# A change to a kernel

A Trainium2 kernel in raw Bass. Each change is traced through the code before it is run; then its result is given, and at the end why.

## The inputs

The reference program's inputs, by name, type and shape:

~~~text
x: float32 [16, 128, 256]
ctx_512: float32 [16, 128, 64]
L0_xattn_Wq: float32 [256, 256]
L0_xattn_Wkv_expand: float32 [512, 64]
L0_xattn_Wout: float32 [256, 256]
L0_ffn_gate_w: float32 [256, 32]
L0_ffn_w_gate: float32 [32, 256, 96]
L0_ffn_w_up: float32 [32, 256, 96]
L0_ffn_w_down: float32 [32, 96, 256]
~~~

## The kernel

This version passes the check below. Parts that the changes do not touch are left out, as marked.

~~~python
from contextlib import ExitStack
import concourse.bass as bass
from concourse import mybir
F32 = mybir.dt.float32
BF16 = mybir.dt.bfloat16
I32 = mybir.dt.int32
ALU = mybir.AluOpType
ACT = mybir.ActivationFunctionType
ET = mybir.EngineType
AX_X = mybir.AxisListType.X
P = 128
NB, D = 16, 256
NH, HD = 16, 16
SEG, DIL = 64, 2
GR = SEG // DIL
NG = P // GR
PAIRS = D // 32
LAT = 64
NE, INTER, TOPK = 32, 96, 8
# ... lines 20 to 42 left out
class Steps:
    def __init__(self, sem, names):
        self.sem, self.names = sem, names.split()
    def at(self, tile, name):
        return len(self.names) * tile + self.names.index(name) + 1
def there(tile):
    return not isinstance(tile, int) or tile >= 0
ROOT = "veps half shift seed n1 n2 n3 z c1 c2 c3 c4"
def first_token(g):
    return SEG * (g // DIL) + g % DIL
def build(nc, x, ctx_in, wq, wkv, wout, gate_w, w_gate, w_up, w_down, out):
    stack = ExitStack()
    with stack:
        def sb(name, shape, dt=F32):
            return stack.enter_context(nc.sbuf_tensor(name, shape, dt))
        def sem(name):
            return stack.enter_context(nc.semaphore(name))
        xg = [nc.dram_tensor(f"queues{h}", (XG_ROWS, XW), F32).ap() for h in range(PARTS)]
        yg = [nc.dram_tensor(f"results{h}", (Y_ROWS, D), F32).ap() for h in range(PARTS)]
        bank = [stack.enter_context(nc.psum_tensor(f"bank{i}", [P, 512], F32)) for i in range(8)]
        pA, pC, pX, pO, pW = bank[0], bank[1], bank[2], bank[3], bank[4]
# ... lines 64 to 66 left out
        x1 = sb("x1", [P, 2, D])
# ... lines 68 to 72 left out
        gw = sb("gw", [P, 2, NE])
        wqT = sb("wqT", [P, 2, D])
        woT = sb("woT", [P, 2, D])
        wkvT = sb("wkvT", [P, 2 * D])
        ident = sb("ident", [P, P])
        identb = sb("identb", [P, P], BF16)
        causal = sb("causal", [P, P], BF16)
        before = sb("before", [P, P], BF16)
        onesb = sb("onesb", [P, P], BF16)
        ones32 = sb("ones32", [P, NE])
        own = sb("own", [P, D])
        qmask = sb("qmask", [P, 2])
# ... lines 85 to 106 left out
        cT = sb("cT", [P, P])
        kP = sb("kP", [P, 2, 2, 4, P])
        vX = sb("vX", [P, 2, PAIRS, 4, HD])
        xT = sb("xT", [P, 2, 2, P])
        qS = sb("qS", [P, 2, 2, P])
# ... lines 112 to 116 left out
        rX = sb("rX", [P, NH, HD])
        rT = sb("rT", [P, 2, P])
        oT = sb("oT", [P, 2, P])
        yB = sb("yB", [P, D])
# ... lines 121 to 125 left out
        pickb = sb("pickb", [P, NE], BF16)
        seen = sb("seen", [P, NE], BF16)
# ... lines 128 to 132 left out
        posg = sb("posg", [P, NE])
# ... lines 134 to 165 left out
        tab_g = sb("tab_g", [1, PARTS, TAB + 2 * LEAD], I32)
        tab_w = sb("tab_w", [1, PARTS, TAB + 2 * LEAD], I32)
        tab_x = sb("tab_x", [1, PARTS, TAB + 2 * LEAD], I32)
        tab_d = sb("tab_d", [1, PARTS, TAB], I32)
        tab_p = sb("tab_p", [1, PARTS, NE], I32)
        tab_n = sb("tab_n", [1, PARTS], I32)
        tab_t = sb("tab_t", [1, PARTS], I32)
        tab_f = sb("tab_f", [1, 2, TAB])
        shift_y = sb("shift_y", [P, PARTS, NE])
        xt = sb("xt", [P, UN, XW])
        xtT = sb("xtT", [P, 2, 2, P])
        th = sb("th", [P, 2, INTER])
        tg = sb("tg", [P, 2, INTER])
        hg = sb("hg", [P, 2, INTER])
        hT = sb("hT", [INTER, 2, P])
        wcol = sb("wcol", [P, UN])
        ys = sb("ys", [P, UN, D])
        fin = sb("fin", [P, 2, D])
        x_in = [sem("x_in0"), sem("x_in1")]
        ctx_loaded = sem("ctx_loaded")
        small_loaded = sem("small_loaded")
# ... lines 187 to 203 stand in the diff
        peF = [{n: sem(f"peF{h}_{n}") for n in ("xT", "gu", "hT", "y")} for h in range(PARTS)]
        actF = [{n: sem(f"actF{h}_{n}") for n in ("xT", "th")} for h in range(PARTS)]
        dveF = [{n: sem(f"dveF{h}_{n}") for n in ("w", "tg", "hg", "hT", "y")} for h in range(PARTS)]
        drained = sem("drained")
        xt_free = sem("xt_free")
        poolY = Steps(sem("poolY"), "slot row eqs sum16 sum8 sum4 sum2 sum1 idx")
        dveC = Steps(sem("dveC"), f"s0 a0 s1 a1 {ROOT} y0 y1")
        scattered = [sem(f"scattered{k}") for k in range(2)]
        idle_zero = sem("idle_zero")
        pad_zero = [sem(f"pad_zero{h}") for h in range(PARTS)]
        tail_zero = [sem(f"tail_zero{h}") for h in range(PARTS)]
        results_in = [sem(f"results_in{h}") for h in range(PARTS)]
        xt_in = [[sem(f"xt_in{h}_{k}") for k in range(UN)] for h in range(PARTS)]
        y_out = [[sem(f"y_out{h}_{k}") for k in range(UN // 2)] for h in range(PARTS)]
        added = [sem(f"added{b}") for b in range(NB)]
        stored = [sem(f"stored{k}") for k in range(2)]
        gate_v = w_gate.rearrange("e (p k) i -> p e (k i)", k=2)
        up_v = w_up.rearrange("e (p k) i -> p e (k i)", k=2)
        down_v = w_down.rearrange("e i d -> i e d")
        wgu_v = wgu[:, :].rearrange("p (e g k) -> p e g k", e=NE, g=2)
        block = stack.enter_context(nc.Block())
        def three_stages(eng, step, tables):
            def at(k, par):
                if isinstance(k, int):
                    step(*(t if 0 <= t < NB else None for t in (k, k - 1, k - 2)), par)
                else:
                    step(k, k - 1, k - 2, par)
# ... lines 231 to 251 left out
        def _(sp):
# ... lines 253 to 277 left out
            for h in range(PARTS):
# ... lines 279 to 293 left out
                for t, row in zip((2, 3, 4, 5), rows_of(UN)):
                    if t >= UN:
                        sp.wait_ge(peF[h]["xT"], t - UN + 1)
# ... lines 297 to 300 left out
                with sp.Fori(0, rounds) as j:
                    rows = rows_of(j * UN + 2 * UN)
                    for u in range(UN):
                        t = j * UN + u
                        turned, written = sp.snap(t + 3), sp.snap(t + 1)
                        sp.wait_ge(peF[h]["xT"], turned)
# ... lines 307 to 323 left out
        def _(pool):
# ... lines 325 to 334 left out
            put(pool.memset, ident[:, :], 0.0)
            put(pool.memset, causal[:, :], 0.0)
            put(pool.memset, onesb[:, :], 1.0)
            put(pool.memset, ones32[:, :], 1.0)
            put(pool.memset, qmask[:, :], float(HD) ** -0.5)
# ... lines 340 to 344 left out
            put(pool.memset, seen[:, :], 0.0)
            for tab in (tab_g, tab_w, tab_x):
                put(pool.memset, tab[:, :, :], 0)
            for m in (ident,):
# ... lines 349 to 351 left out
            for g in range(NG):
                rows = slice(GR * g, GR * (g + 1))
                put(pool.memset, own_v[rows, :, g % DIL, :], 1.0)
                for k, most in ((0, HD - 1), (1, -HD)):
                    put(pool.affine_select, out=qmask[rows, k:k + 1], in_=qmask[rows, k:k + 1],
# ... lines 357 to 361 left out
                put(pool.affine_select, out=before[rows, :].rearrange("p (a b i) -> p a b i", a=2, b=2),
                                       in_=onesb[rows, :].rearrange("p (a b i) -> p a b i", a=2, b=2),
                                       compare_op=ALU.is_gt, fill=0.0, base=-first_token(g),
                                       pattern=[[SEG, 2], [1, 2], [DIL, GR]], channel_multiplier=-DIL)
            put(pool.affine_select, out=upto[:, :], in_=onesb[0:NE, 0:NE], compare_op=ALU.is_ge, fill=0.0,
                                   base=0, pattern=[[1, NE]], channel_multiplier=-1)
            put(pool.affine_select, out=under[:, :], in_=onesb[0:NE, 0:NE], compare_op=ALU.is_gt, fill=0.0,
# ... lines 369 to 374 left out
            put(pool.tensor_copy, identb[:, :], ident[:, :])
# ... lines 376 to 381 left out
            def mask_x(a, par):
# ... lines 383 to 386 left out
                if there(a - 2):
                    pool.wait_ge(peA.sem, peA.at(a - 2, "o"))
                pool.tensor_tensor(gm[:, par, :], xs[:, bass.ds(a, 1), :].rearrange("p a d -> p (a d)"),
                                   own[:, :], ALU.mult).then_inc(poolA.sem, 1)
                pool.tensor_copy(ct[:, par, 0:LAT], cs[:, bass.ds(a, 1), :].rearrange("p a d -> p (a d)")
                                 ).then_inc(poolA.sem, 1)
            def step(a, b, r, par):
                if a is not None and not (isinstance(a, int) and a == NB - 1):
                    mask_x(a + 1, 1 - par)
                if r is not None:
                    h = part[0]
                    pool.wait_ge(dveR.sem, dveR.at(r, "idx"))
                    pool.tensor_copy(xs[:, bass.ds(r, 1), :].rearrange("p r d -> p (r d)"), x2[:, par, 0:D]
                                     ).then_inc(kept, 1)
                    for k in range(TOPK):
                        pool.indirect_dma_start(
                            xg[h], bass.IndirectOffsetOnAxis(ap=xidx[:, par, k:k + 1], axis=0),
                            x2[:, par, :], None,
                            bounds_check=last_row, oob_is_err=False).then_inc(scattered[par], 16)
# ... lines 406 to 413 left out
            for h in range(PARTS):
                for b in range(START[h], START[h + 1]):
# ... lines 416 to 418 left out
                    pool.tensor_tensor(slz[:, 1, :], slz[:, 0, :], shift_y[:, h, :], ALU.add).then_inc(s, 1)
                    pool.wait_ge(s, poolY.at(b, "row"))
                    pool.tensor_tensor(eqsY[:, :, :], slz[:, 1, :].unsqueeze(1).to_broadcast([P, TOPK, NE]),
                                       eq[:, b, :, :], ALU.mult).then_inc(s, 1)
                    for n in (16, 8, 4, 2, 1):
                        pool.wait_ge(s, poolY.at(b, {16: "eqs", 8: "sum16", 4: "sum8", 2: "sum4", 1: "sum2"}[n]))
                        pool.tensor_tensor(eqsY[:, :, 0:n], eqsY[:, :, 0:n], eqsY[:, :, n:2 * n], ALU.add
                                           ).then_inc(s, 1)
                    pool.wait_ge(s, poolY.at(b, "sum1"))
                    pool.tensor_scalar(yidx[:, b, :], eqsY[:, :, 0], zrow[:, 0:1], None, ALU.add).then_inc(s, 1)
                    pool.wait_ge(s, poolY.at(b, "idx"))
            for h in range(PARTS):
                pool.wait_ge(kept, START[h + 1])
                pool.wait_ge(results_in[h], 16)
                for k in range(TOPK):
                    for b in range(START[h], START[h + 1]):
                        if k:
                            pool.wait_ge(added[b], 16 * k)
                        pool.indirect_dma_start(
                            xs[:, b, :], None, yg[h],
                            bass.IndirectOffsetOnAxis(ap=yidx[:, b, k:k + 1], axis=0),
                            bounds_check=Y_ROWS - 1, oob_is_err=True, compute_op=ALU.add
                        ).then_inc(added[b], 16)
        @block.tensor
        def _(pe):
            pe.wait_ge(consts, N_CONST)
            pe.wait_ge(small_loaded, 16 * 4)
            for m in range(2):
                for kk in range(2):
                    pe.transpose(bank[4][:, (kk * 2 + m) * P:(kk * 2 + m + 1) * P],
                                 pr[:, 0, :, :].rearrange("p a b -> p (a b)")[:, m * D + kk * P:m * D + kk * P + P],
                                 ident[:, :])
                    ins = pe.transpose(bank[5][:, (kk * 2 + m) * P:(kk * 2 + m + 1) * P],
                                 pr[:, 1, :, :].rearrange("p a b -> p (a b)")[:, m * D + kk * P:m * D + kk * P + P],
                                 ident[:, :])
            for m in range(4):
                ins = pe.transpose(bank[6][0:LAT, m * P:(m + 1) * P],
                                   prT[:, 0, :, :].rearrange("p a b -> p (a b)")[:, m * LAT:(m + 1) * LAT],
                                   ident[:, :])
            ins.then_inc(wt_ps, 1)
            pe.wait_ge(wt_sb, 3)
            def scores(b, g, par):
                m = g // 2
                pe.matmul(pS[g % 2][:, :], identb[:, :],
                          causal[:, :].unsqueeze(1).to_broadcast([P, 4, P]),
                          start=True, stop=False)
                pe.matmul(pS[g % 2][:, :], qS[:, g % 2, m, :], kP[:, par, m, :, :],
                          start=False, stop=True).then_inc(peB.sem, 1)
            def turn_probs(b, g, bank_read):
                pe.wait_ge(actB.sem, actB.at(b, f"e{g}"))
                if bank_read is not None:
                    pe.wait_ge(*bank_read)
                for q in range(4):
                    ins = pe.transpose(pT[g % 2][:, q * P:(q + 1) * P], pr[:, g % 2, q, :], ident[:, :])
                ins.then_inc(peB.sem, 1)
            def values(b, g, par):
                pe.wait_ge(actB.sem, actB.at(b, f"T{g}"))
                m, s = g // 2, g % 2
                for q in range(4):
                    ins = pe.matmul(pO[32 * q:32 * q + 32, m * P:(m + 1) * P],
                                    vX[:, par, 4 * m + q, 2 * s:2 * s + 2, :].rearrange("p a c -> p (a c)"),
                                    prT[:, s, q, :], start=(s == 0), stop=(s == 1),
                                    tile_position=(0, 32 * q))
                ins.then_inc(peB.sem, 1)
# ... lines 483 to 497 stand in the diff
                    pe.transpose(pC[:, 0:P], ct[:, par, :], ident[:, :]).then_inc(peA.sem, 1)
                    for j in range(PAIRS):
                        for g in range(NG):
                            blk32 = gT[GR * g:GR * (g + 1), j * 32:(j + 1) * 32]
                            ins = pe.matmul(pA[GR * g:GR * (g + 1), D + j * 32:D + (j + 1) * 32], blk32, blk32,
# ... lines 503 to 514 stand in the diff
                        pe.matmul(pC[:, m * P:(m + 1) * P], wkvT[:, m * P:(m + 1) * P], cT[:, :],
                                  start=True, stop=True)
# ... lines 517 to 533 stand in the diff
                            ins = pe.matmul(pA[GR * g:GR * (g + 1), j * 32:(j + 1) * 32],
                                            eAT[GR * g:GR * (g + 1), j, :],
                                            gm[GR * g:GR * (g + 1), par, j * 32:(j + 1) * 32],
# ... lines 537 to 562 stand in the diff
                    pe.wait_ge(dveB.sem, dveB.at(b, "rX"))
                    for m in range(2):
# ... lines 565 to 581 stand in the diff
                pe.matmul(pW[:, 0:NE], onesb[:, :], seen[:, :], start=True, stop=True)
                pe.matmul(pW[0:NE, NE:NE + 1], seen[:, :], onesb[:, 0:1], start=True, stop=True
                          ).then_inc(peH.sem, 1)
                pe.wait_ge(dveH.sem, dveH.at(h, "earlier"))
                pe.matmul(pW[0:NE, NE + 1:NE + 2], upto[:, :], nblkb[:, :], start=True, stop=True)
                pe.matmul(pW[:, 64:64 + NE], onesb[0:NE, :], nund[:, :], start=True, stop=True)
                pe.matmul(pW[0:1, 96:96 + NE], took[:, :], ident[0:NE, 0:NE], start=True, stop=True)
                pe.matmul(pW[0:1, 130:131], nblkb[:, :], onesb[0:NE, 0:1], start=True, stop=True
                          ).then_inc(peH.sem, 1)
                pe.wait_ge(dveH.sem, dveH.at(h, "n"))
                pe.matmul(pW[0:1, 160:160 + TAB], onesb[0:NE, 0:1], past[:, :], start=True, stop=True)
                pe.matmul(pW[0:1, 300:300 + TAB], skipb[:, :], past[:, :], start=True, stop=True
                          ).then_inc(peH.sem, 1)
                pe.wait_ge(dveH.sem, dveH.at(h, "tx"))
            three_stages(pe, step, tables)
            pe.wait_ge(experts_loaded, 16 * 3 * (NE // 8))
            for h in range(PARTS):
                rounds = pe.value_load(tab_n[0:1, h:h + 1], min_val=1, max_val=MAXB // UN)
                def block_T(t, u, j):
                    s = u % UN
                    pe.wait_ge(xt_in[h][s], 16 * (j + (u // UN + 1)))
                    if there(t - 2):
                        pe.wait_ge(actF[h]["xT"], t - 1)
                    for kk in range(2):
                        ins = pe.transpose(bank[u % 2][:, kk * P:(kk + 1) * P],
                                           xt[:, s, kk:D:2], ident[:, :])
                    ins.then_inc(peF[h]["xT"], 1)
                def gu(t, u, e):
                    pe.wait_ge(actF[h]["xT"], t + 1)
                    if there(t - 2):
                        pe.wait_ge(dveF[h]["hg"], t - 1)
                    for kk in range(2):
                        ins = pe.matmul(bank[2 + u % 2][:, 0:2 * INTER].rearrange("p (g i) -> p g i", g=2),
                                        xtT[:, u % 2, kk, :],
                                        wgu[:, bass.ds(e, 4 * INTER)].rearrange(
                                            "p (g k i) -> p g k i", g=2, k=2)[:, :, kk, :],
                                        start=(kk == 0), stop=(kk == 1))
                    ins.then_inc(peF[h]["gu"], 1)
                def turn_h(t, u):
                    pe.wait_ge(dveF[h]["hg"], t + 1)
                    pe.transpose(bank[4 + u % 2][0:INTER, 0:P], hg[:, u % 2, :], ident[:, :]
# ... lines 623 to 642 left out
        def _(act):
            act.dma_start(pr[:, 0, :, :].rearrange("p a b -> p (a b)").rearrange("p (m d) -> p m d", m=2),
                          wq.rearrange("(m p) d -> p m d", p=P)).then_inc(small_loaded, 16)
            act.dma_start(pr[:, 1, :, :].rearrange("p a b -> p (a b)").rearrange("p (m d) -> p m d", m=2),
                          wout.rearrange("(m p) d -> p m d", p=P)).then_inc(small_loaded, 16)
            act.dma_start(prT[:, 0, 0:2, :].rearrange("p a b -> p (a b)").rearrange("p (m l) -> p m l", m=4),
                          wkv.rearrange("(m p) l -> p m l", p=P)).then_inc(small_loaded, 16)
            act.dma_start(gw[:, :, :], gate_w.rearrange("(k p) e -> p k e", p=P)).then_inc(small_loaded, 16)
            act.wait_ge(consts, N_CONST)
            act.wait_ge(wt_ps, 1)
            act.copy(wqT[:, :, :].rearrange("p a b -> p (a b)"), bank[4][:, :]).then_inc(wt_sb, 1)
            act.copy(woT[:, :, :].rearrange("p a b -> p (a b)"), bank[5][:, :]).then_inc(wt_sb, 1)
            act.copy(wkvT[0:LAT, :], bank[6][0:LAT, :]).then_inc(wt_sb, 1)
            def exps(b, g):
                act.wait_ge(dveB.sem, dveB.at(b, f"m{g}"))
                for q in range(4):
                    hd = 8 * (g // 2) + 2 * q + g % 2
                    ins = act.activation(pr[:, g % 2, q, :], pS[g % 2][:, q * P:(q + 1) * P], ACT.Exp,
                                         bias=nmax[:, 4 * g + q:4 * g + q + 1], accum_out=den[:, hd:hd + 1])
                ins.then_inc(actB.sem, 1)
            def probs_T(b, g):
                act.wait_ge(peB.sem, peB.at(b, f"T{g}"))
                act.copy(prT[:, g % 2, :, :].rearrange("p a b -> p (a b)"), pT[g % 2][:, :]).then_inc(actB.sem, 1)
            def flat2(t):
# ... lines 667 to 690 stand in the diff
                        rows = slice(32 * q, 32 * q + 32)
                        act.copy(kP[rows, par, :, q, :], pC[rows, 0:D].rearrange("p (m k) -> p m k", m=2))
# ... lines 693 to 713 stand in the diff
                    act.wait_ge(dveH.sem, dveH.at(PARTS - 1, "tx"))
                rounds = act.value_load(tab_n[0:1, h:h + 1], min_val=1, max_val=MAXB // UN)
                def block_T(t, u):
                    act.wait_ge(peF[h]["xT"], t + 1)
                    if there(t - 2):
                        act.wait_ge(peF[h]["gu"], t - 1)
                    act.copy(xtT[:, u % 2, :, :].rearrange("p a b -> p (a b)"), bank[u % 2][:, 0:D]
                             ).then_inc(actF[h]["xT"], 1)
                def tanh(t, u):
                    act.wait_ge(peF[h]["gu"], t + 1)
                    if there(t - 2):
                        act.wait_ge(dveF[h]["tg"], t - 1)
                    act.activation(th[:, u % 2, :], bank[2 + u % 2][:, 0:INTER], ACT.Tanh, scale=0.5
                                   ).then_inc(actF[h]["th"], 1)
                for t in range(3):
                    block_T(t, t)
                for t in range(2):
                    tanh(t, t)
                with act.Fori(0, rounds) as j:
                    for u in range(UN):
# ... lines 734 to 737 left out
        def _(dve):
# ... lines 739 to 741 left out
            def stats(steps, t, names, i, src):
                dve.bn_stats(st6[:, i, :], src).then_inc(steps.sem, 1)
                dve.wait_ge(steps.sem, steps.at(t, names[0]))
                hold()
                dve.bn_aggr(mv[:, i, :], st6[:, i, :]).then_inc(steps.sem, 1)
            def root(steps, t, i0, i1):
# ... lines 748 to 751 left out
                dve.tensor_scalar(ve[:, n], var, EPS, None, ALU.add).then_inc(s, 1)
                dve.tensor_scalar(nh[:, n], var, EPS, -0.5, ALU.add, ALU.mult).then_inc(s, 1)
# ... lines 754 to 756 left out
                dve.tensor_scalar(ry[:, n].bitcast(I32), half[:, n], -1.0, MAGIC, ALU.mult, ALU.add).then_inc(s, 1)
                after("seed")
                dve.tensor_tensor(rt[:, n], ry[:, n], nh[:, n], ALU.mult).then_inc(s, 1)
                after("n1")
                dve.tensor_tensor(rt[:, n], rt[:, n], ry[:, n], ALU.mult).then_inc(s, 1)
                after("n2")
                dve.scalar_tensor_tensor(ry[:, n], rt[:, n], 1.5, ry[:, n], ALU.add, ALU.mult).then_inc(s, 1)
                after("n3")
                dve.tensor_scalar(rz[:, n], ry[:, n], 1.5, None, ALU.mult).then_inc(s, 1)
                dve.tensor_tensor(rt[:, n], ry[:, n], nh[:, n], ALU.mult).then_inc(s, 1)
                after("c1")
                dve.tensor_tensor(rt[:, n], rt[:, n], ry[:, n], ALU.mult).then_inc(s, 1)
                after("c2")
                dve.scalar_tensor_tensor(rt[:, n], rt[:, n], 5.0 / 3.0, rt[:, n], ALU.add, ALU.mult).then_inc(s, 1)
                after("c3")
                dve.scalar_tensor_tensor(rz[:, n], rt[:, n], 1.25, rz[:, n], ALU.add, ALU.mult).then_inc(s, 1)
                after("c4")
            def scaled(dst, src, i):
                return dve.tensor_scalar(dst, src, mv[:, i, 0:1], rz[:, i:i + 1], ALU.subtract, ALU.mult)
            def xrow(t):
                return xs[:, bass.ds(t, 1), 0:D].rearrange("p t d -> p (t d)")
            def flat2(t):
                return t[:, :, :].rearrange("p a b -> p (a b)")
            def maxes(b, g):
                dve.wait_ge(peB.sem, peB.at(b, f"S{g}"))
                dve.tensor_reduce(nmax[:, 4 * g:4 * g + 4],
                                  pS[g % 2][:, :].rearrange("p (h k) -> p h k", h=4),
                                  AX_X, ALU.max, negate=True).then_inc(dveB.sem, 1)
            def turn_x(a, par):
                dve.wait_ge(poolA.sem, poolA.at(a, "gm"))
                dve.transpose(gT[:, :], gm[:, par, :]).then_inc(dveA.sem, 1)
            def step(a, b, r, par):
                if a is not None:
                    A, s = (lambda name: dveA.at(a, name)), dveA.sem
                if b is not None:
# ... lines 792 to 801 stand in the diff
                    dve.tensor_reduce(mA[:, :], scr, AX_X, ALU.max).then_inc(s, 1)
# ... lines 803 to 810 stand in the diff
                    dve.wait_ge(s, A("sum"))
# ... lines 812 to 819 stand in the diff
                                      pA[:, 0:D].rearrange("p (j c) -> p j c", j=PAIRS),
                                      rA[:, :].unsqueeze(2).to_broadcast([P, PAIRS, 32]), ALU.mult).then_inc(s, 1)
                    dve.wait_ge(s, A("scale"))
# ... lines 823 to 830 stand in the diff
                        dve.wait_ge(dveB.sem, dveB.at(r, "aggr"))
                    if a is not None:
                        dve.wait_ge(s, A("aggr"))
                    root(dveN, k, 0 if a is not None else 1, 2 if r is not None else 1)
                    if a is not None:
                        scaled(x1[:, par, :], oA[:, :], 0).then_inc(dveN.sem, 1 if r is not None else 2)
                    if r is not None:
                        if there(r - 2):
                            dve.wait_ge(scattered[par], 16 * TOPK // 2 * (r - par))
                            dve.wait_ge(kept, r - 1)
                        scaled(x2[:, par, 0:D], yB[:, :], 1).then_inc(dveN.sem, 1 if a is not None else 2)
                if a is not None and not (isinstance(a, int) and a == NB - 1):
                    turn_x(a + 1, 1 - par)
                if b is not None:
                    dve.wait_ge(actB.sem, actB.at(b, "e3"))
# ... lines 846 to 854 stand in the diff
                    dve.wait_ge(t, R("clamp"))
                    hold()
                    dve.max(m8[:, :], lc[:, :]).then_inc(t, 1)
                    dve.wait_ge(t, R("m8"))
                    hold()
                    dve.match_replace(lr[:, :], m8[:, :], lc[:, :], 1.0).then_inc(t, 1)
                    dve.wait_ge(t, R("mr"))
                    dve.tensor_scalar(pick[:, :], lr[:, :], 0.5, None, ALU.is_gt).then_inc(t, 1)
                    dve.tensor_scalar(pickb[:, :], lr[:, :], 0.5, None, ALU.is_gt).then_inc(t, 1)
                    dve.wait_ge(t, R("pick"))
                    dve.tensor_tensor_scan(rk[:, :], ones32[:, :], pick[:, :], 0.0, ALU.mult, ALU.add).then_inc(t, 1)
                    dve.wait_ge(t, R("rk"))
                    dve.tensor_tensor(rk[:, :], rk[:, :], pick[:, :], ALU.mult).then_inc(t, 1)
                    dve.wait_ge(actR.sem, actR.at(r, "e"))
                    dve.scalar_tensor_tensor(ew[:, :], er[:, :], 1.0, pick[:, :], ALU.mult, ALU.mult,
# ... lines 870 to 881 stand in the diff
                    dve.tensor_tensor(posg[:, :], pos, earlier[:, :], ALU.add).then_inc(t, 1)
                    dve.wait_ge(t, R("posg"))
                    dve.tensor_scalar(fits[:, :], posg[:, :], float(CAP), None, ALU.is_lt).then_inc(t, 1)
                    dve.wait_ge(t, R("fits"))
                    dve.tensor_tensor(rank[:, :], rk[:, :], fits[:, :], ALU.mult).then_inc(t, 1)
                    dve.scalar_tensor_tensor(x2[:, par, D:XW],
                                             ew[:, :], ri[:, 0:1], fits[:, :], ALU.mult, ALU.mult).then_inc(t, 1)
                    dve.tensor_tensor(seen[:, :], seen[:, :], pickb[:, :], ALU.add).then_inc(t, 1)
                    dve.wait_ge(t, R("rank"))
                    dve.tensor_tensor(eqr, rank[:, :].unsqueeze(1).to_broadcast([P, TOPK, NE]), rankc[:, :, :],
                                      ALU.is_equal).then_inc(t, 1)
                    dve.wait_ge(t, R("eq"))
                    dve.scalar_tensor_tensor(eqs[:, :, :], sl.unsqueeze(1).to_broadcast([P, TOPK, NE]), -FAR,
                                             eqr, ALU.add, ALU.mult).then_inc(t, 1)
                    dve.wait_ge(t, R("eqs"))
                    dve.tensor_reduce(idf[:, :], eqs[:, :, :], AX_X, ALU.add).then_inc(t, 1)
                    dve.wait_ge(t, R("sum"))
                    dve.tensor_scalar(xidx[:, par, :], idf[:, :], FAR, None, ALU.add).then_inc(t, 1)
            turn_x(0, 0)
            def tables(h):
# ... lines 902 to 904 left out
                dve.tensor_scalar(room[:, :], gone[:, :], -1.0, float(CAP), ALU.mult, ALU.add).then_inc(s, 1)
# ... lines 906 to 910 left out
                dve.tensor_scalar(junk[:, :], blk128(QT), took[:, 0:1], 0.0, ALU.is_lt, ALU.add,
# ... lines 912 to 914 left out
                dve.tensor_scalar(skipb[:, :], nblk[:, :], -1.0, float(STRIDE // P), ALU.mult, ALU.add).then_inc(s, 1)
                dve.tensor_scalar(nund[:, :], under[:, :], nblk[:, 0:1], None, ALU.mult).then_inc(s, 1)
                dve.tensor_tensor(gone[:, :], gone[:, :], cnt, ALU.add).then_inc(s, 1)
                dve.tensor_tensor(earlier[:, :], earlier[:, :], pW[:, 0:NE], ALU.add).then_inc(s, 1)
                dve.memset(seen[:, :], 0.0).then_inc(s, 1)
# ... lines 920 to 923 left out
                dve.scalar_tensor_tensor(shift_y[:, h, :], pW[:, 64:64 + NE], float(P), eoff[:, :],
                                         ALU.mult, ALU.subtract).then_inc(s, 1)
                dve.tensor_tensor(tab_p[0:1, h, :], pW[0:1, 96:96 + NE], eoff[0:1, :], ALU.add).then_inc(s, 1)
                dve.tensor_scalar(tjunk[:, :], blk4(), pW[0:1, 130:131], 0.0, ALU.is_lt, ALU.add,
# ... lines 928 to 931 left out
                dve.tensor_scalar(tab_t[0:1, h:h + 1], tab_n[0:1, h:h + 1], -16.0 * UN, 16.0 * (MAXB + 1),
                                  ALU.mult, ALU.add).then_inc(s, 1)
# ... lines 934 to 936 left out
                dve.tensor_tensor(tab_f[0:1, 1, :], pW[0:1, 300:300 + TAB], blk[0:1, :], ALU.add).then_inc(s, 1)
                dve.wait_ge(s, H("fe"))
                for tab, first, times, plus in ((tab_g, LEAD, 4 * INTER, 0), (tab_w, LEAD, 1, D), (tab_d, 0, D, 0)):
                    dve.tensor_scalar(tab[0:1, h, first:first + TAB], tab_f[0:1, 0, :], float(times), float(plus),
                                      ALU.mult, ALU.add).then_inc(s, 1)
                dve.wait_ge(s, H("fx"))
                dve.tensor_scalar(tab_x[0:1, h, LEAD:LEAD + TAB], tab_f[0:1, 1, :], float(P), None, ALU.mult
# ... lines 944 to 949 left out
            for h in range(PARTS):
# ... lines 951 to 958 left out
                def gate(t, u):
                    if there(t - 2):
# ... lines 961 to 963 left out
                    dve.scalar_tensor_tensor(tg[:, u % 2, :], th[:, u % 2, :], 1.0, ps[:, 0:INTER], ALU.add, ALU.mult
                                             ).then_inc(dveF[h]["tg"], 1)
                    dve.wait_ge(dveF[h]["tg"], t + 1)
                    dve.tensor_tensor(hg[:, u % 2, :], tg[:, u % 2, :], ps[:, INTER:2 * INTER], ALU.mult
# ... lines 968 to 971 left out
                def y(t, u, j):
# ... lines 973 to 976 left out
                    dve.tensor_scalar(ys[:, u, :], bank[6 + u % 2][:, 0:D], wcol[:, u:u + 1], 0.5,
                                      ALU.mult, ALU.mult).then_inc(dveF[h]["y"], 1)
# ... lines 979 to 994 left out
                dve.wait_ge(peF[h]["xT"], rounds * UN + AHEAD)
# ... lines 996 to 1001 left out
            for c in range(NB // 2):
                for i in range(2):
                    dve.wait_ge(added[2 * c + i], 16 * TOPK)
                    stats(dveC, c, (f"s{i}",), i, xs[:, 2 * c + i, :])
# ... lines 1006 to 1027 left out
~~~

## The check

Each version is built for the chip and then run in the instruction-level simulator with its race detector on. The run must end, and the outputs must be finite and agree with the reference within bounds. A version can fail by a data race, a semaphore race, a deadlock, NaN or inf, wrong values, a read of memory that it has not written, or a refusal by the build. The simulator fills memory that was never written with NaN and refuses most reads of bytes that still belong to an earlier tile.

## Change 1, to the kernel above

~~~diff
--- before.py
+++ after.py
@@ -187,17 +187,18 @@
         experts_loaded = sem("experts_loaded")
         consts = sem("consts")
         wt_ps, wt_sb = sem("wt_ps"), sem("wt_sb")
-        peA = Steps(sem("peA"), "cT s kv o")
-        actA = Steps(sem("actA"), "cT e v")
+        peA = Steps(sem("peA"), "cT s kv o x1T q")
+        actA = Steps(sem("actA"), "cT e v q")
+        actX = Steps(sem("actX"), "xT")
         dveA = Steps(sem("dveA"), "gT max sub sum inv turn scale add stats aggr")
         poolA = Steps(sem("poolA"), "gm ct")
         kept = sem("kept")
-        peB = Steps(sem("peB"), "x1T q S0 S1 T0 S2 V0 T1 S3 V1 T2 V2 T3 V3 rT y")
-        actB = Steps(sem("actB"), "x1T q e0 e1 T0 e2 T1 e3 T2 T3 rT")
+        peB = Steps(sem("peB"), "S0 S1 T0 S2 V0 T1 S3 V1 T2 V2 T3 V3 rT y")
+        actB = Steps(sem("actB"), "e0 e1 T0 e2 T1 e3 T2 T3 rT")
         dveB = Steps(sem("dveB"), "m0 m1 m2 m3 inv rX oT add stats aggr")
         dveN = Steps(sem("dveN"), ROOT + " x1 x2")
         peR = Steps(sem("peR"), "x2T lg pos")
-        actR = Steps(sem("actR"), "x2T e")
+        actR = Steps(sem("actR"), "e")
         dveR = Steps(sem("dveR"), "top clamp m8 mr pick pickb rk rk2 ew ri slot posg fits rank w seen eq eqs sum idx")
         peH = Steps(sem("peH"), "count place table")
         dveH = Steps(sem("dveH"), "room min took nblk nblkb skipb nund gone earlier reset cum past sh tp n n2 tt fe fx tg tw td tx")
@@ -483,15 +484,15 @@
             def step(a, b, r, par):
                 pb = 1 - par
                 if b is not None:
-                    pe.wait_ge(dveN.sem, dveN.at(b, "x1"))
-                    if there(b - 2):
-                        pe.wait_ge(dveR.sem, dveR.at(b - 2, "posg"))
-                    for kk in range(2):
-                        ins = pe.transpose(pX[:, kk * P:(kk + 1) * P], x1[:, pb, kk * P:(kk + 1) * P], ident[:, :])
-                    ins.then_inc(peB.sem, 1)
+                    pe.wait_ge(actA.sem, actA.at(b, "q"))
+                    scores(b, 0, pb)
+                    scores(b, 1, pb)
                 if a is not None:
                     if there(a - 1):
                         pe.wait_ge(dveA.sem, dveA.at(a - 1, "scale"))
+                    if there(a - 3):
+                        pe.wait_ge(dveR.sem, dveR.at(a - 3, "posg"))
+                    elif a > 0:
                         pe.wait_ge(actA.sem, actA.at(a - 1, "v"))
                     pe.wait_ge(poolA.sem, poolA.at(a, "ct"))
                     pe.wait_ge(dveA.sem, dveA.at(a, "gT"))
@@ -503,12 +504,8 @@
                                             start=True, stop=True, tile_position=(GR * g, GR * g))
                     ins.then_inc(peA.sem, 1)
                 if b is not None:
-                    pe.wait_ge(actB.sem, actB.at(b, "x1T"))
-                    for m in range(2):
-                        for kk in range(2):
-                            ins = pe.matmul(pX[:, m * P:(m + 1) * P], wqT[:, kk, m * P:(m + 1) * P],
-                                            xT[:, 0, kk, :], start=(kk == 0), stop=(kk == 1))
-                    ins.then_inc(peB.sem, 1)
+                    turn_probs(b, 0, None)
+                    scores(b, 2, pb)
                 if a is not None:
                     pe.wait_ge(actA.sem, actA.at(a, "cT"))
                     for m in range(2):
@@ -517,17 +514,15 @@
                     pe.matmul(pC[:, D:2 * D], cT[:, :], wkvT[:, D:2 * D], start=True, stop=True
                               ).then_inc(peA.sem, 1)
                 if b is not None:
-                    pe.wait_ge(actB.sem, actB.at(b, "q"))
-                    scores(b, 0, pb)
-                    scores(b, 1, pb)
-                    turn_probs(b, 0, None)
-                    scores(b, 2, pb)
-                if a is not None:
-                    pe.wait_ge(dveA.sem, dveA.at(a, "turn"))
-                if b is not None:
                     if there(b - 1):
                         pe.wait_ge(dveB.sem, dveB.at(b - 1, "add"))
                     values(b, 0, pb)
+                    turn_probs(b, 1, None)
+                    scores(b, 3, pb)
+                if a is not None:
+                    pe.wait_ge(dveA.sem, dveA.at(a, "turn"))
+                if b is not None:
+                    values(b, 1, pb)
                 if a is not None:
                     for j in range(PAIRS):
                         for g in range(NG):
@@ -537,26 +532,19 @@
                                             start=True, stop=True, tile_position=(GR * g, GR * g))
                     ins.then_inc(peA.sem, 1)
                 if b is not None:
-                    turn_probs(b, 1, None)
-                    scores(b, 3, pb)
-                    values(b, 1, pb)
                     turn_probs(b, 2, (actB.sem, actB.at(b, "T0")))
+                    values(b, 2, pb)
+                    turn_probs(b, 3, (actB.sem, actB.at(b, "T1")))
+                if a is not None:
+                    pe.wait_ge(dveN.sem, dveN.at(a, "x1"))
+                    for kk in range(2):
+                        ins = pe.transpose(pX[:, kk * P:(kk + 1) * P], x1[:, par, kk * P:(kk + 1) * P], ident[:, :])
+                    ins.then_inc(peA.sem, 1)
                 if r is not None:
                     pe.wait_ge(dveN.sem, dveN.at(r + 2, "x2"))
-                    if b is None:
-                        pe.wait_ge(dveR.sem, dveR.at(r - 1, "posg"))
                     for kk in range(2):
                         ins = pe.transpose(pX[:, D + kk * P:D + (kk + 1) * P], x2[:, par, kk * P:(kk + 1) * P],
                                            ident[:, :])
-                    ins.then_inc(peR.sem, 1)
-                if b is not None:
-                    values(b, 2, pb)
-                    turn_probs(b, 3, (actB.sem, actB.at(b, "T1")))
-                if r is not None:
-                    pe.wait_ge(actR.sem, actR.at(r, "x2T"))
-                    for kk in range(2):
-                        ins = pe.matmul(pX[:, 0:NE], xT[:, 1, kk, :], gw[:, kk, :],
-                                        start=(kk == 0), stop=(kk == 1))
                     ins.then_inc(peR.sem, 1)
                 if b is not None:
                     values(b, 3, pb)
@@ -565,17 +553,32 @@
                         ins = pe.transpose(pO[:, D + m * P:D + (m + 1) * P],
                                            rX[:, 8 * m:8 * m + 8, :].rearrange("p h c -> p (h c)"), ident[:, :])
                     ins.then_inc(peB.sem, 1)
+                if a is not None or r is not None:
+                    pe.wait_ge(actX.sem, actX.at(a if a is not None else r + 2, "xT"))
                 if r is not None:
-                    pe.wait_ge(dveR.sem, dveR.at(r, "pickb"))
-                    pe.matmul(pX[:, NE:2 * NE], before[:, :], pickb[:, :], start=True, stop=False)
-                    pe.matmul(pX[:, NE:2 * NE], onesb[:, :], seen[:, :], start=False, stop=True
-                              ).then_inc(peR.sem, 1)
+                    if a is not None:
+                        pe.wait_ge(actA.sem, actA.at(a, "v"))
+                    for kk in range(2):
+                        ins = pe.matmul(pC[:, 0:NE], xT[:, 1, kk, :], gw[:, kk, :],
+                                        start=(kk == 0), stop=(kk == 1))
+                    ins.then_inc(peR.sem, 1)
+                if a is not None:
+                    for m in range(2):
+                        for kk in range(2):
+                            ins = pe.matmul(pX[:, m * P:(m + 1) * P], wqT[:, kk, m * P:(m + 1) * P],
+                                            xT[:, 0, kk, :], start=(kk == 0), stop=(kk == 1))
+                    ins.then_inc(peA.sem, 1)
                 if b is not None:
                     pe.wait_ge(dveB.sem, dveB.at(b, "oT"))
                     for kk in range(2):
                         ins = pe.matmul(pO[:, D:2 * D], oT[:, kk, :], woT[:, kk, :],
                                         start=(kk == 0), stop=(kk == 1))
                     ins.then_inc(peB.sem, 1)
+                if r is not None:
+                    pe.wait_ge(dveR.sem, dveR.at(r, "pickb"))
+                    pe.matmul(pC[:, NE:2 * NE], before[:, :], pickb[:, :], start=True, stop=False)
+                    pe.matmul(pC[:, NE:2 * NE], onesb[:, :], seen[:, :], start=False, stop=True
+                              ).then_inc(peR.sem, 1)
             def tables(h):
                 pe.wait_ge(dveR.sem, dveR.at(START[h + 1] - 1, "seen"))
                 pe.wait_ge(actB.sem, actB.at(min(START[h + 1], NB - 1), "T3"))
@@ -667,24 +670,21 @@
                 return t.rearrange("p a b -> p (a b)")
             def step(a, b, r, par):
                 if b is not None:
-                    act.wait_ge(peB.sem, peB.at(b, "x1T"))
-                    act.copy(flat2(xT[:, 0, :, :]), pX[:, 0:D]).then_inc(actB.sem, 1)
+                    exps(b, 0)
                 if a is not None:
                     act.wait_ge(peA.sem, peA.at(a, "cT"))
                     act.copy(cT[:, :], pC[:, 0:P]).then_inc(actA.sem, 1)
                 if b is not None:
-                    act.wait_ge(peB.sem, peB.at(b, "q"))
-                    for s in range(2):
-                        ins = act.activation(flat2(qS[:, s, :, :]), pX[:, 0:D], ACT.Copy, scale=qmask[:, s:s + 1])
-                    ins.then_inc(actB.sem, 1)
+                    exps(b, 1)
+                    probs_T(b, 0)
                 if a is not None:
                     act.wait_ge(dveA.sem, dveA.at(a, "sub"))
                     act.activation(flat2(eA[:, :, :]), flat2(sA[:, :, :]), ACT.Exp, scale=float(HD) ** -0.5
                                    ).then_inc(actA.sem, 1)
                 if b is not None:
-                    exps(b, 0)
-                    exps(b, 1)
-                    probs_T(b, 0)
+                    exps(b, 2)
+                    probs_T(b, 1)
+                    exps(b, 3)
                 if a is not None:
                     act.wait_ge(peA.sem, peA.at(a, "kv"))
                     for q in range(4):
@@ -693,21 +693,27 @@
                     act.copy(vX[:, par, :, 0:4:3, :],
                              pC[:, D:2 * D].rearrange("p (j s c) -> p j s c", s=2, c=HD)).then_inc(actA.sem, 1)
                 if b is not None:
-                    exps(b, 2)
-                    probs_T(b, 1)
-                    exps(b, 3)
                     probs_T(b, 2)
-                if r is not None:
-                    act.wait_ge(peR.sem, peR.at(r, "x2T"))
-                    act.copy(flat2(xT[:, 1, :, :]), pX[:, D:2 * D]).then_inc(actR.sem, 1)
-                if b is not None:
                     probs_T(b, 3)
+                if a is not None or r is not None:
+                    if a is not None:
+                        act.wait_ge(peA.sem, peA.at(a, "x1T"))
+                    if r is not None:
+                        act.wait_ge(peR.sem, peR.at(r, "x2T"))
+                    n0, n1 = (0 if a is not None else 1), (2 if r is not None else 1)
+                    act.copy(xT[:, n0:n1, :, :].rearrange("p n a b -> p (n a b)"), pX[:, n0 * D:n1 * D]
+                             ).then_inc(actX.sem, 1)
+                if b is not None:
+                    act.wait_ge(peB.sem, peB.at(b, "rT"))
+                    act.copy(flat2(rT[:, :, :]), pO[:, D:2 * D]).then_inc(actB.sem, 1)
+                if a is not None:
+                    act.wait_ge(peA.sem, peA.at(a, "q"))
+                    for s in range(2):
+                        ins = act.activation(flat2(qS[:, s, :, :]), pX[:, 0:D], ACT.Copy, scale=qmask[:, s:s + 1])
+                    ins.then_inc(actA.sem, 1)
                 if r is not None:
                     act.wait_ge(dveR.sem, dveR.at(r, "clamp"))
                     act.activation(er[:, :], lc[:, :], ACT.Exp).then_inc(actR.sem, 1)
-                if b is not None:
-                    act.wait_ge(peB.sem, peB.at(b, "rT"))
-                    act.copy(flat2(rT[:, :, :]), pO[:, D:2 * D]).then_inc(actB.sem, 1)
             three_stages(act, step, lambda h: None)
             for h in range(PARTS):
                 if h == 0:
@@ -792,10 +798,15 @@
                     B, v = (lambda name: dveB.at(b, name)), dveB.sem
                 if r is not None:
                     R, t = (lambda name: dveR.at(r, name)), dveR.sem
+                if b is not None:
+                    maxes(b, 0)
+                if r is not None:
                     dve.wait_ge(peB.sem, peB.at(r, "y"))
                     dve.tensor_tensor(yB[:, :], pO[:, D:2 * D], x1[:, par, :], ALU.add).then_inc(dveB.sem, 1)
                     dve.wait_ge(dveB.sem, dveB.at(r, "add"))
                     stats(dveB, r, ("stats",), 1, yB[:, :])
+                if b is not None:
+                    maxes(b, 1)
                 if a is not None:
                     dve.wait_ge(peA.sem, peA.at(a, "s"))
                     scr = pA[:, D:2 * D].rearrange("p (j k) -> p j k", j=PAIRS)
@@ -803,8 +814,6 @@
                     dve.wait_ge(s, A("max"))
                     dve.tensor_tensor(sA[:, :, :], scr, mA[:, :].unsqueeze(2).to_broadcast([P, PAIRS, GR]),
                                       ALU.subtract).then_inc(s, 1)
-                if b is not None:
-                    maxes(b, 0)
                 if a is not None:
                     dve.wait_ge(actA.sem, actA.at(a, "e"))
                     dve.tensor_reduce(dA[:, :], eA[:, :, :], AX_X, ALU.add).then_inc(s, 1)
@@ -812,8 +821,9 @@
                     dve.reciprocal(rA[:, :], dA[:, :]).then_inc(s, 1)
                     dve.transpose(flat2(eAT), flat2(eA)).then_inc(s, 1)
                 if b is not None:
-                    maxes(b, 1)
                     maxes(b, 2)
+                if b is not None:
+                    maxes(b, 3)
                 if a is not None:
                     dve.wait_ge(peA.sem, peA.at(a, "o"))
                     dve.tensor_tensor(oA[:, :].rearrange("p (j c) -> p j c", j=PAIRS),
@@ -823,8 +833,6 @@
                     dve.tensor_tensor(oA[:, :], oA[:, :], xrow(a), ALU.add).then_inc(s, 1)
                     dve.wait_ge(s, A("add"))
                     stats(dveA, a, ("stats",), 0, oA[:, :])
-                if b is not None:
-                    maxes(b, 3)
                 if a is not None or r is not None:
                     k = a if a is not None else r + 2
                     if r is not None:
@@ -846,9 +854,12 @@
                     dve.reciprocal(rden[:, :], den[:, :]).then_inc(v, 1)
                     dve.wait_ge(v, B("inv"))
                     dve.tensor_copy(rX[:, :, :], rden[:, :].unsqueeze(2).to_broadcast([P, NH, HD])).then_inc(v, 1)
+                if b is not None:
+                    dve.wait_ge(actB.sem, actB.at(b, "rT"))
+                    dve.tensor_tensor(flat2(oT), pO[:, 0:D], flat2(rT), ALU.mult).then_inc(v, 1)
                 if r is not None:
                     dve.wait_ge(peR.sem, peR.at(r, "lg"))
-                    lg = pX[:, 0:NE]
+                    lg = pC[:, 0:NE]
                     dve.tensor_reduce(top[:, :], lg, AX_X, ALU.max).then_inc(t, 1)
                     dve.wait_ge(t, R("top"))
                     dve.tensor_scalar(lc[:, :], lg, top[:, 0:1], LOW, ALU.subtract, ALU.max).then_inc(t, 1)
@@ -870,12 +881,9 @@
                                              accum_out=es[:, :]).then_inc(t, 1)
                     dve.wait_ge(t, R("ew"))
                     dve.reciprocal(ri[:, :], es[:, :]).then_inc(t, 1)
-                if b is not None:
-                    dve.wait_ge(actB.sem, actB.at(b, "rT"))
-                    dve.tensor_tensor(flat2(oT), pO[:, 0:D], flat2(rT), ALU.mult).then_inc(v, 1)
                 if r is not None:
                     dve.wait_ge(peR.sem, peR.at(r, "pos"))
-                    pos = pX[:, NE:2 * NE]
+                    pos = pC[:, NE:2 * NE]
                     sl = slot[:, bass.ds(r, 1), :].rearrange("p r e -> p (r e)")
                     eqr = eq[:, bass.ds(r, 1), :, :].rearrange("p r k e -> p (r k) e")
                     dve.tensor_tensor(sl, pos, eoff[:, :], ALU.add).then_inc(t, 1)
~~~

### Trace

1. The hunks, in order.
- Step lists: `peA` gains x1T and q, `actA` gains q, new `actX` "xT"; `peB`, `actB` and `actR` shrink. `dveB` stays "m0 m1 m2 m3 inv rX oT add stats aggr".
- PE top of step: x1 transpose removed, S0 and S1 moved up; new posg(a-3) wait before writing pC and pA.
- PE middle: q matmul for b removed; T0, S2, V0, T1, S3, V1 reordered around kv and o; x1T now for tile a into pX.
- PE end: lg and pos move from pX to pC; q for tile a into pX; y before pos.
- ACT: exps, probs_T, one joint xT copy (`actX`), rT, qS, er reordered.
- DVE: `maxes(b, 0)` moves above add/stats of r, m1 below it, m2 and m3 together; oT moves before the router; lg and pos read pC.

2. Do the counted orders on PE and ACT match their lists? PE for b: S0 S1 T0 S2 V0 T1 S3 V1 T2 V2 T3 V3 rT y, equal to `peB`. For a: cT, s, kv, o, x1T, q, equal to `peA`. For r: x2T, lg, pos. ACT for b: e0 e1 T0 e2 T1 e3 T2 T3 rT; for a: cT e v q; for r: e. All match. `actX` increments once per step k in 0..17, and PE waits `a if a is not None else r + 2`, which is k. These close.

3. Does pC stay safe now that it holds logits? At step a, `pe.transpose(pC[:, 0:P], ct...)` needs the older readers finished. For a=1 and 2 the `elif a > 0` wait covers v(a-1). For a=3 onward, posg(a-3) is the last DVE read of pC; pos(a-3) was issued in step a-1 after PE's `actA.at(a - 1, "v")` wait, so posg also covers v(a-1). Inside a step, lg waits on v(a).
At k=16 and 17 there is no a, so lg writes pC without a posg wait. PE has by then waited on `dveN.at(r + 2, "x2")`; DVE issues that x2 after `dve.wait_ge(t, R("posg"))` of the previous tile. Closed.

4. pX and xT. ACT's joint copy waits for x1T and x2T; PE writes q into pX only after `actX`. qS reads pX after q, and the next x1T follows `actA.at(b, "q")` at the top of the next step. At k=17 no b exists, but k=16 made no q. For xT, the ACT overwrite of step k+1 waits on a transpose issued behind the lg and q matmuls, and the Trainium skill's TensorE page says matmuls complete in program order. qS of tile a is overwritten only after q(a), behind S3 of b on PE. Closed.

5. Is there a cycle among the engines? Step with a, b and r: PE issues S0, S1 and s; DVE does m0, add, stats, aggr, m1, max, sub; ACT does e0, cT, e1, T0, e, then e2. PE needs e0 for T0, cT for kv, T0 for V0, e1 for T1, then issues S3. DVE waits on e, then does turn, m2, m3; PE's `turn` wait comes after S3, so m3 can be reached. o follows, then x1, then x1T. ACT's joint copy sits behind T3, which PE issues before x1T. PE reaches rT from V3 and rX; `e3` is on ACT before that. oT needs rT, and PE's lg comes before its y wait. clamp follows lg. No cycle.

6. Does DVE still increment `dveB` in its list's order? `at(t, name)` is 10t + index + 1. At k=1 (b=0, r None): m0 m1 m2 m3 inv rX oT bring the count to 7. At k=2 (b=1, r=0) the new order is:
`maxes(b, 0)`, whose `.then_inc(dveB.sem, 1)` makes 8;
`dve.tensor_tensor(yB[:, :], pO[:, D:2 * D], x1[:, par, :], ALU.add).then_inc(dveB.sem, 1)` makes 9;
bn_stats makes 10; bn_aggr makes 11; m1 makes 12.
The list wants add(0)=8, stats(0)=9, aggr(0)=10, m0(1)=11. So m0(1) has taken the value of add(0), and each of the next three is one late.

7. What do the waits then see? `dve.wait_ge(dveB.sem, dveB.at(r, "add"))` is `>= 8`. It is met by the completion of m0(1), before the add has completed. Next `stats` issues `dve.bn_stats(st6[:, i, :], src)` with src `yB[:, :]`, the very bytes the add writes. Then `steps.at(t, names[0])` is 9, met by the add, and `bn_aggr` reads st6 while bn_stats need not be complete. The wait for aggr(0)=10 before `root` is met by bn_stats, so mv can also be read early.

8. Could DVE's queue order or the drain save it? The Trainium skill's VectorE page says the drain does not make a same-engine read-after-write safe, and that a semaphore or an intervening op is what removed the stale read. Between the add and bn_stats stand only the wait, already met, and no other datapath instruction. `hold()` is defined in left-out lines, but it stands after bn_stats, so it cannot order the add against bn_stats. The read of yB is unordered.

9. Does the slip reach other engines? PE's V0 waits on `dveB.at(b - 1, "add")`, = 8 at b=1, met by m0(1), while the add reads `pO[:, D:2 * D]` in the same bank that V0 writes. But `values` also waits on T0(b), which follows e0(b) on ACT, which waits for at(1, "m0") = 11, reached only when aggr has completed. So V0 is ordered after the add; this PSUM suspicion closes. ACT's e0 merely starts later than intended.

10. Is it persistent, and which class? From m1 the count is aligned again: m1(1)=12. The next step has count 17, m0(2) makes 18 = add(1), so the same slip occurs for r=0..14. At k=17 there is no b; the count is 157, add(15)=158, correct. In the middle loop b and r are both present, so it recurs. All increments of `dveB` come from one in-order engine and each wait is always met by the same increment, so the semaphore itself is not ambiguous; the memory behind it is unordered. No deadlock results, since every awaited total is still reached.

11. Operand legality: lg and pos in pC are fp32 PSUM reads with one PSUM input each; the joint xT copy reads 512 fp32, one bank. No new SBUF allocation. Nothing here refuses the build.

12. Weighing: the certain fault is moving `maxes(b, 0)` ahead of add/stats/aggr(b-1) on the same semaphore, `dveB`. It is first met at k=2, on every schedule, as bn_stats reading yB not ordered after its writer. Wrong values could follow only later, behind the race detector. The forecast is a data race.

Verdict before the run: it fails with a data race (chance of passing: 4 in 100).

### Result

The version failed with a data race.

~~~text
RaceCondition: Single-core race (core 0)
READ(yB) without proper synchronization with prior op WRITE(yB) which is DVE instruction #58, but this READ is only synchronized with DVE instructions through #57.
Prior Instruction I-4616 : DVE TensorTensor wait:S[peB]>=14 out=[dt.float32@yB_set:[[256, 128], [1, 256]]] in=[dt.float32@bank3_set+256:[[512, 128], [1, 256]], dt.float32@x1_set:[[512, 128], [1, 256]]] op=AluOpType.add  update:S[dveB]++1
Current Instruction I-4618 : DVE BNStats wait:S[dveB]>=8 out=[dt.float32@st6_set+6:[[12, 128], [1, 6]]] in=[dt.float32@yB_set:[[256, 128], [1, 256]]]  update:S[dveB]++1
~~~

## Trying a fix

Steps 6 and 7 found this fault. Prior I-4616 is the add that writes yB; current I-4618 is bn_stats, whose S[dveB]>=8 is met by m0(1). A repair must count add, stats and aggr apart from the maxes, since either can come first; their own Steps keeps the moved `maxes(b, 0)`.

~~~diff
--- before.py
+++ after.py
@@ -196,5 +196,6 @@
         peB = Steps(sem("peB"), "S0 S1 T0 S2 V0 T1 S3 V1 T2 V2 T3 V3 rT y")
         actB = Steps(sem("actB"), "e0 e1 T0 e2 T1 e3 T2 T3 rT")
-        dveB = Steps(sem("dveB"), "m0 m1 m2 m3 inv rX oT add stats aggr")
+        dveB = Steps(sem("dveB"), "m0 m1 m2 m3 inv rX oT")
+        dveY = Steps(sem("dveY"), "add stats aggr")
         dveN = Steps(sem("dveN"), ROOT + " x1 x2")
         peR = Steps(sem("peR"), "x2T lg pos")
@@ -516,5 +517,5 @@
                 if b is not None:
                     if there(b - 1):
-                        pe.wait_ge(dveB.sem, dveB.at(b - 1, "add"))
+                        pe.wait_ge(dveY.sem, dveY.at(b - 1, "add"))
                     values(b, 0, pb)
                     turn_probs(b, 1, None)
@@ -803,7 +804,7 @@
                 if r is not None:
                     dve.wait_ge(peB.sem, peB.at(r, "y"))
-                    dve.tensor_tensor(yB[:, :], pO[:, D:2 * D], x1[:, par, :], ALU.add).then_inc(dveB.sem, 1)
-                    dve.wait_ge(dveB.sem, dveB.at(r, "add"))
-                    stats(dveB, r, ("stats",), 1, yB[:, :])
+                    dve.tensor_tensor(yB[:, :], pO[:, D:2 * D], x1[:, par, :], ALU.add).then_inc(dveY.sem, 1)
+                    dve.wait_ge(dveY.sem, dveY.at(r, "add"))
+                    stats(dveY, r, ("stats",), 1, yB[:, :])
                 if b is not None:
                     maxes(b, 1)
@@ -837,5 +838,5 @@
                     k = a if a is not None else r + 2
                     if r is not None:
-                        dve.wait_ge(dveB.sem, dveB.at(r, "aggr"))
+                        dve.wait_ge(dveY.sem, dveY.at(r, "aggr"))
                     if a is not None:
                         dve.wait_ge(s, A("aggr"))
~~~

`dveY` counts 3r+1, 3r+2, 3r+3 and `dveB` counts seven per tile, each in issue order, also at k=1 and k=17. bn_stats then waits for the add itself, and V0 waits for the add that reads pO. The e0 wait no longer implies aggr, but no printed reader rests on that. The risks are one more semaphore, a left-out line that names a dropped step, and a second race in the reordered code; all look small. Chance of passing: 88 in 100.

The patched version passed the check.

The run confirms the whole patch for the simulator; the patched version was not run on a chip. It cures the fault: each wait is met by its own producer, `maxes(b, 0)` stays moved, and the cost is one semaphore. "must count" overstates, since moving `maxes(b, 0)` back below `stats` also restores the list order. "either can come first" is false: where both stand, m0 is first.

## Why change 1 failed

The rule that decides it comes from the code: `Steps.at` turns list position into a semaphore value, so instructions must increment in list order, with the overlapped tiles taken together. Before the change the add, bn_stats and bn_aggr of one tile preceded m0 of the next, so each wait matched its producer. A chip is exposed too: the VectorE page says the drain does not make a same-engine read-after-write safe. Its measured cases are other shapes; stale data for this pair is not run.

The trace in hindsight. Step 6 decided it by its count, and its order is the one that the run reported.

Step 7 is false in "so mv can also be read early". m3(1) waits on S3, which PE issues after `turn_probs(b, 1, None)`, hence after e1, which waits for `at(1, "m1")` = 12. aggr makes 11, so bn_aggr is complete before `root`. With a present, `dve.wait_ge(s, A("aggr"))` stands there as well.

Step 7's st6 claim rests on the left-out `hold()`; the failing run stopped before testing it. Step 9's closing of V0 and the slip for r=0..14 in step 10 recount correctly. The patched version settles the pC, pX and cycle doubts of steps 3 to 5 for the simulator.

To carry over. When an instruction that increments a position-counted semaphore moves past others on the same semaphore, recount each increment against the name list with the tiles overlapped, and check that every wait is met by its own producer.
